# A change to a kernel

A Trainium2 kernel in raw Bass. Each change is traced through the code before it is run; then its result is given, and at the end why.

## The inputs

From the reference program:

~~~python
kernel_name = 'mk_cond_seq_d1_seqx_r4_f95b9b'
~~~

The reference program's inputs, by name, type and shape:

~~~text
x: float32 [64, 64, 256]
cond_1024: float32 [64, 256]
L0_cond_W_mod: float32 [256, 1536]
L0_cond_b_mod: float32 [1536]
L0_cond_W_qkv: float32 [256, 3072]
L0_cond_W_out: float32 [1024, 256]
L0_cond_b_out: float32 [256]
L0_cond_W1: float32 [256, 1024]
L0_cond_b1: float32 [1024]
L0_cond_W2: float32 [1024, 256]
L0_cond_b2: float32 [256]
~~~

## The kernel

This version passes the check below. Parts that the changes do not touch are left out, as marked.

~~~python
import concourse.bass as bass
from concourse import mybir
from contextlib import ExitStack
F32 = mybir.dt.float32
F32R = mybir.dt.float32r
ALU = mybir.AluOpType
ACT = mybir.ActivationFunctionType
AX = mybir.AxisListType
P = 128
BATCH, SEQ, DIM = 64, 64, 256
HEADS, DH = 16, 64
INNER = HEADS * DH
MLP = 1024
EPS = 1e-5
TILES = 2
TOK = TILES * P
NB = TOK // SEQ
STEPS = BATCH * SEQ // TOK
DC = DIM // P
PAIRS = HEADS // 2
MC = MLP // P
HALF = 512
HP = HALF // P
BLOCK = 32
SH1, SC1, SH2, SC2 = range(4)
UNITS = ["v0", "v1", "v2", "ln2t", "v3", "ln1t", "ff1_0", "ff1_1", "ff1_2", "ff1_3", "qk0", "qk1", "qk2", "qk3",
         "qk4", "qk5", "ff2_0", "o0", "ff2_1", "qk6", "qk7", "o1"]
BANK = {unit: i % 3 for i, unit in enumerate(UNITS)}
END_BANK = {"ln2t": 2, "ff1_0": 1, "ff1_1": 0, "ff1_2": 2, "ff1_3": 1, "ff2_0": 0, "ff2_1": 2}
class Turn:
    def __init__(self, made, before):
        self.made, self.before = made, before
        self.halves = None
def turns(engine, s):
    if isinstance(s, int):
        counts = [s - 1, s, s + 1, s + 2]
    else:
        counts = [engine.snap(s - 1), s, engine.snap(s + 1), engine.snap(s + 2)]
    return [Turn(counts[i + 1], counts[i]) for i in range(3)]
def count_halves(engine, s, this):
    this.halves = [2 * s + 1, 2 * s + 2] if isinstance(s, int) else [engine.snap(s * 2 + 1), engine.snap(s * 2 + 2)]
def hold(engine, sem, count):
    if not isinstance(count, int) or count > 0:
        engine.wait_ge(sem, count)
def apart(engine, passed, count):
    if not isinstance(count, int):
        engine.sem_inc(passed, 1)
def dit_block_kernel(nc, x, cond, w_mod, b_mod, w_qkv, w_out, b_out, w1, b1, w2, b2, out):
    ctx = ExitStack()
    with ctx:
        def sb(name, shape, dt=F32):
            return ctx.enter_context(nc.sbuf_tensor(name, shape, dt))
        def sem(name):
            return ctx.enter_context(nc.semaphore(name))
        def sems(name, n):
            return [sem(f"{name}{i}") for i in range(n)]
# ... lines 57 to 67 left out
        h1_hi, h1_lo = (sb(f"h1_{k}", [P, DC, TOK], F32R) for k in ("hi", "lo"))
        h2_hi, h2_lo = (sb(f"h2_{k}", [P, DC, TOK], F32R) for k in ("hi", "lo"))
        h1 = sb("h1", [P, DC, TOK])
        h2 = sb("h2", [P, DC, TOK])
        x_ln, xn1, x_res, xn2, gate1, gate2, o_buf, x2, y_buf = (
            sb(n, [P, TILES, DIM]) for n in
            ("x_ln", "xn1", "x_res", "xn2", "gate1", "gate2", "o_buf", "x2", "y_buf"))
        x2_last = xn1
        bout_bc = sb("bout_bc", [P, DIM])
        b2_bc = sb("b2_bc", [P, DIM])
        b1_col = sb("b1_col", [P, MC])
# ... lines 79 to 105 left out
        gate_rows = nc.dram_tensor("gate_rows", (BATCH, 2, DIM), F32, kind="Internal").ap()
        dense = [ctx.enter_context(nc.psum_tensor(f"dense{i}", [P, 2, TOK], F32)) for i in range(3)]
        s_ps = [ctx.enter_context(nc.psum_tensor(f"scores{i}", [P, HALF], F32)) for i in range(2)]
        pt_ps = ctx.enter_context(nc.psum_tensor("probs_t_ps", [P, HALF], F32))
        av_ps = [ctx.enter_context(nc.psum_tensor(f"att{i}", [P, HALF], F32)) for i in range(2)]
# ... lines 111 to 118 left out
        qk_done, ff1_done, ff2_done, o_done = sems("qk_done", 8), sems("ff1_done", 4), sems("ff2_done", 2), sems("o_done", 2)
# ... lines 120 to 122 left out
        h1_hi_made, h2_hi_made = sem("h1_hi_made"), sem("h2_hi_made")
# ... lines 124 to 128 left out
        o_biased, y_biased = sems("o_biased", 2), sems("y_biased", 2)
        var1_made, rstd1_made, var2_made, rstd2_made = sem("var1_made"), sem("rstd1_made"), sems("var2_made", 2), sems("rstd2_made", 2)
        norm_made, h1_made, h2_made = sems("norm_made", 4), sem("h1_made"), sem("h2_made")
# ... lines 132 to 135 left out
        PARTS = [(wqkv_hi[:, :, n:n + HALF], wqkv_lo[:, :, n:n + HALF], stage_q[:, :, n:n + HALF], stage_in[0], 16)
# ... lines 137 to 139 left out
        Q_PARTS, K_PARTS, V_PARTS = 2, 3, 4
# ... lines 141 to 148 left out
        SMALL = len(small_sources)
        OUT_PARTS, ALL_PARTS = V_PARTS + PAIRS // 2, len(PARTS)
        block = ctx.enter_context(nc.Block())
        @block.sync
        def _(sp):
# ... lines 154 to 156 left out
            def load_x(d, turn):
                hold(sp, xn1_made[1], turn.before)
                src = x_v[d] if isinstance(d, int) else x_v[bass.ds(d, 1), :, :, :].squeeze(0)
                sp.dma_start(x_ln[:, :, :], src).then_inc(x_in, 16)
# ... lines 161 to 165 left out
            def load_gate(tile, g, d, loaded):
                for b in range(2):
                    src = gates_v[d, b, g] if isinstance(d, int) else gates_v[bass.ds(d, 1), b, g, :, :].squeeze(0)
                    sp.dma_start(tile[SEQ * b:SEQ * (b + 1), :, :], src.partition_broadcast(SEQ)).then_inc(loaded, 16)
# ... lines 170 to 174 left out
            def load_small(i):
                if i >= 3:
                    sp.wait_ge(w_lo_made, V_PARTS + i - 2)
                sp.dma_start(PARTS[V_PARTS + i][2], small_sources[i]).then_inc(small_in[i % 3], 16)
# ... lines 179 to 190 left out
            load_x(1, Turn(2, 1))
            sp.dma_start(bout_bc[:, :], b_out.partition_broadcast(P)).then_inc(consts_in, 16)
            sp.dma_start(b2_bc[:, :], b2.partition_broadcast(P)).then_inc(consts_in, 16)
            sp.dma_start(b1_col[:, :], b1.rearrange("(m p) -> p m", p=P),
# ... lines 195 to 221 left out
        def _(pe):
# ... lines 223 to 231 left out
            def pe_mm(ps, a, b, start, stop):
                return nc.tensor.matmul(ps, a, b, start=start, stop=stop)
            def scores(t, half, this):
                hold(pe, sub_made[2 * (1 - t) + half], this.before if t == 0 else this.made)
                if half == 0 and t == 0:
                    for u in range(8):
                        pe.wait_ge(qk_made[u], this.made)
                apart(pe, pe_passed, this.made)
                for i in range(HP):
                    pair = HP * half + i
                    for b in range(2):
                        tok = slice(t * P + b * SEQ, t * P + (b + 1) * SEQ)
                        for h in range(2):
                            rows = slice(DH * h, DH * (h + 1))
                            last = pe_mm(s_ps[half][rows, i * P + b * SEQ:i * P + (b + 1) * SEQ],
                                         qk[rows, pair, tok], qk[rows, PAIRS + pair, tok], True, True)
                last.then_inc(s_done[2 * t + half], 1)
            def values(u, this):
                t, n = divmod(u, 2)
                bank = BANK[f"v{u}"]
                hold(pe, *drained[bank])
                if u == 0:
                    pe.wait_ge(h1_hi_made, this.made)
                    pe.wait_ge(h1_lo_made, this.made)
                tok, cols = slice(t * P, (t + 1) * P), slice(2 * INNER + n * HALF, 2 * INNER + (n + 1) * HALF)
                three_products(dense[bank][:, :, :].rearrange("p a b -> p (a b)"),
                               [(h1_hi[:, c, tok], h1_lo[:, c, tok], wqkv_hi[:, c, cols], wqkv_lo[:, c, cols])
                                for c in range(DC)], v_done[u])
                drained[bank] = (v_made[u], this.made)
            def transposed(xn, bank, made, done, turn, tiles=range(TILES)):
                hold(pe, *drained[bank])
                for t in tiles:
                    pe.wait_ge(made[t], turn.made)
                for t in tiles:
                    for c in range(DC):
                        last = nc.tensor.transpose(dense[bank][:, c, t * P:(t + 1) * P], xn[:, t, c * P:(c + 1) * P], ident[:, :])
                last.then_inc(done, 1)
            def rows1_transposed(nxt):
                transposed(xn1, BANK["ln1t"], xn1_made, ln1t_done, nxt)
                drained[BANK["ln1t"]] = (scaled1, nxt.made)
            def rows2_transposed(prev):
                transposed(xn2, BANK["ln2t"], xn2_made, ln2t_done, prev)
                drained[BANK["ln2t"]] = (scaled2, prev.made)
            def ff1(u, prev, banks=BANK, h2_parts=0):
                bank = banks[f"ff1_{u}"]
                hold(pe, *drained[bank])
                if u == 0:
                    pe.wait_ge(h2_hi_made, h2_parts or prev.made)
                    pe.wait_ge(h2_lo_made, h2_parts or prev.made)
                for j in range(2):
                    cols = slice((2 * u + j) * P, (2 * u + j + 1) * P)
                    three_products(dense[bank][:, j, :],
                                   [(w1_hi[:, c, cols], w1_lo[:, c, cols], h2_hi[:, c, :], h2_lo[:, c, :])
                                    for c in range(DC)], ff1_done[u] if j == 1 else None)
                drained[bank] = (gelu_made[u], prev.made)
            def project_qk(u, nxt):
                bank = BANK[f"qk{u}"]
                hold(pe, *drained[bank])
                if u == 0:
                    pe.wait_ge(h1_hi_made, nxt.made)
                    pe.wait_ge(h1_lo_made, nxt.made)
                for j in range(2):
                    cols = slice((2 * u + j) * P, (2 * u + j + 1) * P)
                    three_products(dense[bank][:, j, :],
                                   [(wqkv_hi[:, c, cols], wqkv_lo[:, c, cols], h1_hi[:, c, :], h1_lo[:, c, :])
                                    for c in range(DC)], qk_done[u] if j == 1 else None)
                drained[bank] = (qk_made[u], nxt.made)
            def transpose_probs(t, half, this):
                n = 2 * t + half
                if n == 0:
                    hold(pe, pt_made[3], this.before)
                else:
                    pe.wait_ge(pt_made[n - 1], this.made)
                pe.wait_ge(norm_made[n], this.made)
                for i in range(HP):
                    last = nc.tensor.transpose(pt_ps[:, i * P:(i + 1) * P], probs[:, t, half, i * P:(i + 1) * P], ident[:, :])
                last.then_inc(pt_done[n], 1)
            def attend(t, half, this):
                if half == 0:
                    for u in (2 * t, 2 * t + 1):
                        pe.wait_ge(v_made[u], this.made)
                hold(pe, att_lo_made[2 * (1 - t) + half], this.before if t == 0 else this.made)
                pe.wait_ge(pt_made[2 * t + half], this.made)
                apart(pe, pe_passed, this.made)
                for i in range(HP):
                    for h in range(2):
                        head = 2 * (HP * half + i) + h
                        last = pe_mm(av_ps[half][DH * h:DH * (h + 1), i * P:(i + 1) * P],
                                     v[:, t, head * DH:(head + 1) * DH],
                                     probs_t[:, half, i, h, :, :].rearrange("p b q -> p (b q)"), True, True)
                last.then_inc(av_done[2 * t + half], 1)
            def project_out(t, this):
                bank = BANK[f"o{t}"]
                hold(pe, *drained[bank])
                for half in range(2):
                    pe.wait_ge(att_hi_made[2 * t + half], this.made)
                    pe.wait_ge(att_lo_made[2 * t + half], this.made)
                three_products(dense[bank][:, 0, :],
                               [(att_hi[:, t, c, :], att_lo[:, t, c, :], wout_hi[:, c, :], wout_lo[:, c, :])
                                for c in range(PAIRS)], o_done[t])
                drained[bank] = (o_biased[t], this.made)
            def ff2(t, prev, banks=BANK, units=range(4)):
                bank = banks[f"ff2_{t}"]
                if units[0] == 0:
                    hold(pe, *drained[bank])
                tok = slice(t * P, (t + 1) * P)
                for u in units:
                    if t == 0:
                        pe.wait_ge(g_hi_made[u], prev.made)
                        pe.wait_ge(g_lo_made[u], prev.made)
                    three_products(dense[bank][:, 0, :],
                                   [(g_hi[:, m, tok], g_lo[:, m, tok], w2_hi[:, m, :], w2_lo[:, m, :])
                                    for m in (2 * u, 2 * u + 1)], ff2_done[t] if u == 3 else None, u == 0, u == 3)
                drained[bank] = (y_biased[t], prev.made)
            def split(parts):
                pe.wait_ge(w_hi_made, parts)
                pe.wait_ge(w_lo_made, parts)
            def left_by_step(prev, this):
                drained[BANK["o1"]] = (o_biased[1], prev.made)
                drained[BANK["qk6"]], drained[BANK["qk7"]] = (qk_made[6], this.made), (qk_made[7], this.made)
            def first_step():
                _, this, nxt = turns(pe, 0)
                split(V_PARTS)
                values(0, this)
                scores(0, 0, this)
                values(1, this)
                scores(0, 1, this)
                values(2, this)
                values(3, this)
                rows1_transposed(nxt)
                scores(1, 0, this)
                pe.wait_ge(mod_made, 4)
                pe.wait_ge(gates_made, 1)
                transpose_probs(0, 0, this)
                scores(1, 1, this)
                transpose_probs(0, 1, this)
                pe.wait_ge(filled, 5)
                attend(0, 0, this)
                attend(0, 1, this)
                project_qk(0, nxt)
                project_qk(1, nxt)
                transpose_probs(1, 0, this)
                project_qk(2, nxt)
                transpose_probs(1, 1, this)
                project_qk(3, nxt)
                attend(1, 0, this)
                project_qk(4, nxt)
                split(OUT_PARTS)
                project_out(0, this)
                attend(1, 1, this)
                for u in range(5, 8):
                    project_qk(u, nxt)
                project_out(1, this)
            def step(s):
                prev, this, nxt = turns(pe, s)
                left_by_step(prev, this)
                scores(0, 0, this)
                values(0, this)
                scores(0, 1, this)
                values(1, this)
                scores(1, 0, this)
                values(2, this)
                rows2_transposed(prev)
                scores(1, 1, this)
                values(3, this)
                rows1_transposed(nxt)
                for u in range(4):
                    ff1(u, prev)
                for u in range(3):
                    project_qk(u, nxt)
                attend(0, 0, this)
                project_qk(3, nxt)
                project_qk(4, nxt)
                attend(0, 1, this)
                project_qk(5, nxt)
                ff2(0, prev)
                project_out(0, this)
                attend(1, 0, this)
                ff2(1, prev)
                attend(1, 1, this)
                project_qk(6, nxt)
                project_qk(7, nxt)
                project_out(1, this)
            def last_step():
                prev, this, _ = turns(pe, STEPS - 1)
                left_by_step(prev, this)
                scores(0, 0, this)
                values(0, this)
                scores(0, 1, this)
                values(1, this)
                scores(1, 0, this)
                values(2, this)
                rows2_transposed(prev)
                scores(1, 1, this)
                values(3, this)
                transpose_probs(0, 0, this)
                ff1(0, prev)
                transpose_probs(0, 1, this)
                attend(0, 0, this)
                ff1(1, prev)
                attend(0, 1, this)
                transpose_probs(1, 0, this)
                ff1(2, prev)
                transpose_probs(1, 1, this)
                ff1(3, prev)
                attend(1, 0, this)
                attend(1, 1, this)
                project_out(0, this)
                project_out(1, this)
                ff2(0, prev)
                transposed(xn2, END_BANK["ln2t"], xn2_made, ln2t_done, this, range(0, 1))
                drained[END_BANK["ln2t"]] = (scaled2, this.made)
                ff2(1, prev, units=range(0, 2))
                transposed(xn2, END_BANK["ln2t"], xn2_made, ln2t_done, this, range(1, 2))
                drained[END_BANK["ln2t"]] = (scaled2, this.made + 1)
                ff2(1, prev, units=range(2, 4))
                for u in range(4):
                    ff1(u, this, END_BANK, this.made + 1)
                for t in range(TILES):
                    ff2(t, this, END_BANK)
            pe.wait_ge(ident_made, 1)
            pe.wait_ge(cond_in, 16)
            for c in range(DC):
                last = nc.tensor.transpose(s_ps[0][:, c * BATCH:(c + 1) * BATCH], c_in[:, c * P:(c + 1) * P], ident[0:BATCH, 0:BATCH])
            last.then_inc(c_t_done, 1)
            def modulation(ps, w):
                for m in range(2 * DC):
                    for kc in range(DC):
# ... lines 460 to 468 left out
            for u in range(4):
                if u % 2 == 0:
                    split(1 + u // 2)
                project_qk(u, first)
            pe.wait_ge(wmod2_in, 64)
            modulation(pt_ps, wmod2)
# ... lines 475 to 478 left out
            for u in range(4, 8):
                project_qk(u, first)
            first_step()
            split(ALL_PARTS)
# ... lines 483 to 486 left out
        def _(act):
            def copy_bank(dst, src, made):
                nc.scalar.activation(dst, src, ACT.Copy).then_inc(made, 1)
            def high_part(dst, src, whole_made, made, count, cols=slice(0, TOK)):
                act.wait_ge(whole_made, count)
                nc.scalar.activation(dst[:, :, cols], src[:, :, cols], ACT.Copy).then_inc(made, 1)
            def flat(ps):
                return ps[:, :, :].rearrange("p a b -> p (a b)")
            def exp(t, half, this):
                n = 2 * t + half
                act.wait_ge(sub_made[n], this.made)
                e = probs[:, t, half, :]
                nc.scalar.activation(e, e, ACT.Exp, scale=DH ** -0.5).then_inc(exp_made[n], 1)
            def take_v(u, this):
                act.wait_ge(v_done[u], this.made)
                t, n = divmod(u, 2)
                copy_bank(v[:, t, n * HALF:(n + 1) * HALF], flat(dense[BANK[f"v{u}"]]), v_made[u])
            def take_qk(u, nxt):
                act.wait_ge(qk_done[u], nxt.made)
                bank = BANK[f"qk{u}"]
                copy_bank(qk[:, 2 * u:2 * u + 2, :], dense[bank][:, :, :], qk_made[u])
            def gelus(u, prev, banks=BANK):
                act.wait_ge(ff1_done[u], prev.made)
                if u >= 2:
                    act.wait_ge(g_lo_made[u - 2], prev.made)
                for j in range(2):
                    m = 2 * u + j
                    last = nc.scalar.activation(gelu[:, u % 2, j * TOK:(j + 1) * TOK], dense[banks[f"ff1_{u}"]][:, j, :], ACT.Gelu,
                                                bias=b1_col[:, m:m + 1])
                last.then_inc(gelu_made[u], 1)
# ... lines 517 to 522 left out
                                                pt_ps[rows, :].rearrange("p (i h q) -> p i h q", i=HP, h=2), ACT.Copy)
                last.then_inc(pt_made[n], 1)
            def att_high(t, half, this):
                n = 2 * t + half
                act.wait_ge(av_done[n], this.made)
                copy_bank(att_hi[:, t, HP * half:HP * (half + 1), :], av_ps[half][:, :].rearrange("p (i q) -> p i q", i=HP),
                          att_hi_made[n])
            def scores_and_values(this, prev):
                take_v(0, this)
                exp(0, 0, this)
                take_v(1, this)
                exp(0, 1, this)
                take_v(2, this)
                exp(1, 0, this)
                high_part(h2_hi, h2, h2_made, h2_hi_made, prev.made)
                take_v(3, this)
            def first_step():
                _, this, nxt = turns(act, 0)
                take_v(0, this)
                exp(0, 0, this)
                split_high(V_PARTS + 3)
                take_v(1, this)
                exp(0, 1, this)
                take_v(2, this)
                split_high(V_PARTS + 4)
                take_v(3, this)
                split_high(V_PARTS + 5)
                act.wait_ge(w_lo_made, V_PARTS)
                take_pt(0, 0, this)
                exp(1, 0, this)
                take_pt(0, 1, this)
                high_part(h1_hi, h1, h1_made, h1_hi_made, nxt.made)
                exp(1, 1, this)
                split_high(V_PARTS + 6)
                att_high(0, 0, this)
                split_high(V_PARTS + 7)
                att_high(0, 1, this)
                split_high(V_PARTS + 8)
                take_qk(0, nxt)
                take_qk(1, nxt)
                take_pt(1, 0, this)
                take_qk(2, nxt)
                take_pt(1, 1, this)
                take_qk(3, nxt)
                split_high(V_PARTS + 9)
                att_high(1, 0, this)
                take_qk(4, nxt)
                split_high(V_PARTS + 10)
                att_high(1, 1, this)
                split_high(V_PARTS + 11)
                for u in range(5, 8):
                    take_qk(u, nxt)
            def step(s):
                prev, this, nxt = turns(act, s)
                scores_and_values(this, prev)
                exp(1, 1, this)
                gelus(0, prev)
                high_part(h1_hi, h1, h1_made, h1_hi_made, nxt.made)
                for u in range(1, 4):
                    gelus(u, prev)
                for u in range(3):
                    take_qk(u, nxt)
                att_high(0, 0, this)
                take_qk(3, nxt)
                take_qk(4, nxt)
                att_high(0, 1, this)
                take_qk(5, nxt)
                att_high(1, 0, this)
                att_high(1, 1, this)
                take_qk(6, nxt)
                take_qk(7, nxt)
            def last_step():
                prev, this, _ = turns(act, STEPS - 1)
                scores_and_values(this, prev)
                take_pt(0, 0, this)
                exp(1, 1, this)
                take_pt(0, 1, this)
                gelus(0, prev)
                gelus(1, prev)
                att_high(0, 0, this)
                att_high(0, 1, this)
                take_pt(1, 0, this)
                gelus(2, prev)
                take_pt(1, 1, this)
                gelus(3, prev)
                att_high(1, 0, this)
                att_high(1, 1, this)
                for t in range(TILES):
                    high_part(h2_hi, h2, h2_made, h2_hi_made, this.made + t, slice(t * P, (t + 1) * P))
                for u in range(4):
                    gelus(u, this, END_BANK)
            act.wait_ge(c_t_done, 1)
            nc.scalar.activation(c_exp, s_ps[0][:, 0:DC * BATCH], ACT.Exp, scale=-1.0).then_inc(c_exp_made, 1)
            first = Turn(1, 0)
            def split_high(i):
                hi, _, src, arrived, count = PARTS[i]
                act.wait_ge(arrived, count)
                nc.scalar.activation(hi, src, ACT.Copy).then_inc(w_hi_made, 1)
            for i in range(Q_PARTS):
                split_high(i)
            high_part(h1_hi, h1, h1_made, h1_hi_made, 1)
            split_high(Q_PARTS)
            take_qk(0, first)
            take_qk(1, first)
            split_high(K_PARTS)
            take_qk(2, first)
            take_qk(3, first)
            for i in range(3):
                take_qk(4 + i, first)
                split_high(V_PARTS + i)
            take_qk(7, first)
            act.wait_ge(consts_in, 48)
            first_step()
# ... lines 636 to 640 left out
        def _(dve):
            def heads(ap):
                return ap.rearrange("p (g k) -> p g k", k=SEQ)
            def by_row(ap):
                return ap.unsqueeze(2).to_broadcast([P, 2 * HP, SEQ])
            def maxima(t, half, this):
                n = 2 * t + half
                dve.wait_ge(s_done[n], this.made)
                nc.vector.tensor_reduce(row_max[:, t, half, :], heads(s_ps[half][:, :]), AX.X, ALU.max).then_inc(max_made[t], 1)
            def subtract(t, half, this):
                n = 2 * t + half
                dve.wait_ge(max_made[t], this.halves[half])
                nc.vector.tensor_tensor(heads(probs[:, t, half, :]), heads(s_ps[half][:, :]), by_row(row_max[:, t, half, :]),
                                        ALU.subtract).then_inc(sub_made[n], 1)
            def sums(t, half, this):
                n = 2 * t + half
                dve.wait_ge(exp_made[n], this.made)
                nc.vector.tensor_reduce(row_sum[:, t, half, :], heads(probs[:, t, half, :]), AX.X, ALU.add).then_inc(sum_made[t], 1)
                dve.wait_ge(sum_made[t], this.halves[half])
                nc.vector.reciprocal(row_inv[:, t, half, :], row_sum[:, t, half, :]).then_inc(inv_made[t], 1)
# ... lines 661 to 667 left out
            def normalise(src, t, mv, rstd, dst, made):
                nc.vector.tensor_scalar(dst[:, t, :], src[:, t, :], mv[:, t, 0:1], rstd[:, t:t + 1],
                                        ALU.subtract, ALU.mult).then_inc(made[t], 1)
            def ln1_stats(turn, loaded):
                dve.wait_ge(x_in, loaded)
                for t in range(TILES):
                    row_stats(x_ln, t, stats1, mv1, stats1_made, mv1_made if t == 1 else None, turn)
            def ln1_rows(turn):
                dve.wait_ge(rstd1_made, turn.made)
                for t in range(TILES):
                    normalise(x_ln, t, mv1, rstd1, xn1, xn1_made)
            def scale(bank, section, h, done, made, d, count, tiles=range(TILES)):
                dve.wait_ge(done, count)
                n, cols = 2 * len(tiles), slice(tiles[0] * P, (tiles[-1] + 1) * P)
                at_b = slice(d * NB + 2 * tiles[0], d * NB + 2 * tiles[0] + n) if isinstance(d, int) else bass.ds(d * NB, NB)
                nc.vector.tensor_tensor(h[:, :, cols].rearrange("p c (b k) -> p c b k", b=n),
                                        dense[bank][:, :, cols].rearrange("p c (b k) -> p c b k", b=n),
                                        mod_t[:, section, :, at_b].unsqueeze(3).to_broadcast([P, DC, n, SEQ]),
                                        ALU.mult).then_inc(made, 1)
            def scale1(d, nxt):
                scale(BANK["ln1t"], SC1, h1, ln1t_done, scaled1, d, nxt.made)
            def scale2(d, prev):
                scale(BANK["ln2t"], SC2, h2, ln2t_done, scaled2, d, prev.made)
            def scale_last(t, this):
                scale(END_BANK["ln2t"], SC2, h2, ln2t_done, scaled2, STEPS - 1, this.made + t, range(t, t + 1))
            def low_part(lo, src, hi, hi_made, made, count, cols=slice(0, TOK)):
                dve.wait_ge(hi_made, count)
                nc.vector.tensor_tensor(lo[:, :, cols], src[:, :, cols], hi[:, :, cols].bitcast(F32), ALU.subtract).then_inc(made, 1)
            def h1_low(nxt):
                low_part(h1_lo, h1, h1_hi, h1_hi_made, h1_lo_made, nxt.made)
            def h2_low(prev):
                low_part(h2_lo, h2, h2_hi, h2_hi_made, h2_lo_made, prev.made)
            def split_gelu(u, prev):
                dve.wait_ge(gelu_made[u], prev.made)
                g = gelu[:, u % 2, :].rearrange("p (a b) -> p a b", a=2)
                hi, lo = g_hi[:, 2 * u:2 * u + 2, :], g_lo[:, 2 * u:2 * u + 2, :]
                nc.vector.tensor_copy(hi, g).then_inc(g_hi_made[u], 1)
                dve.wait_ge(g_hi_made[u], prev.made)
                nc.vector.tensor_tensor(lo, g, hi.bitcast(F32), ALU.subtract).then_inc(g_lo_made[u], 1)
            def transpose_probs(t, half, h, this):
                if h == 0:
                    dve.wait_ge(norm_made[2 * t + half], this.made)
                    dve.wait_ge(av_done[2 * (1 - t) + half], this.before if t == 0 else this.made)
                    apart(dve, dve_passed, this.made)
                src = probs[:, t, half, :].rearrange("p (i n) -> p i n", i=HP)
                for q in range(0, SEQ, BLOCK):
                    for c in range(0, P, BLOCK):
                        last = nc.vector.transpose(probs_t[c:c + BLOCK, half, :, h, c // SEQ, q:q + BLOCK],
                                                   src[h * SEQ + q:h * SEQ + q + BLOCK, :, c:c + BLOCK])
                if h == 1:
                    last.then_inc(pt_made[2 * t + half], 1)
            def att_low(t, half, this):
                n = 2 * t + half
                dve.wait_ge(att_hi_made[n], this.made)
                pairs = slice(HP * half, HP * (half + 1))
                nc.vector.tensor_tensor(att_lo[:, t, pairs, :], av_ps[half][:, :].rearrange("p (i q) -> p i q", i=HP),
                                        att_hi[:, t, pairs, :].bitcast(F32), ALU.subtract).then_inc(att_lo_made[n], 1)
            def add_bias(t, bank, done, bias, dst, made, turn):
                dve.wait_ge(done[t], turn.made)
                nc.vector.tensor_tensor(dst[:, t, :], dense[bank][:, 0, :], bias[:, :], ALU.add).then_inc(made[t], 1)
            def ln2_stats(t, this, rows=x2):
                dve.wait_ge(x2_made[t], this.made)
                row_stats(rows, t, stats2, mv2, stats2_made, mv2_made[t], this)
            def ln2_rows(t, this, rows=x2):
                dve.wait_ge(rstd2_made[t], this.made)
                normalise(rows, t, mv2, rstd2, xn2, xn2_made)
            def project_biased(t, this):
                add_bias(t, BANK[f"o{t}"], o_done, bout_bc, o_buf, o_biased, this)
            def mlp_biased(t, prev, stores, banks=BANK):
                if t == 0:
                    dve.wait_ge(stored, stores)
                add_bias(t, banks[f"ff2_{t}"], ff2_done, b2_bc, y_buf, y_biased, prev)
            def gated_sum(t, buf, biased, gate, gated, addend, dst, made, turn):
                dve.wait_ge(biased[t], turn.made)
                nc.vector.tensor_tensor(buf[:, t, :], buf[:, t, :], gate[:, t, :], ALU.mult).then_inc(gated[t], 1)
                dve.wait_ge(gated[t], turn.made)
                nc.vector.tensor_tensor(dst[:, t, :], buf[:, t, :], addend[:, t, :], ALU.add).then_inc(made[t], 1)
            def split_low(i):
                dve.wait_ge(w_hi_made, i + 1)
                hi, lo, src, _, _ = PARTS[i]
                nc.vector.tensor_tensor(lo, src, hi.bitcast(F32), ALU.subtract).then_inc(w_lo_made, 1)
            def first_step():
                _, this, nxt = turns(dve, 0)
                count_halves(dve, 0, this)
                maxima(0, 0, this)
                subtract(0, 0, this)
                maxima(0, 1, this)
                subtract(0, 1, this)
                split_low(V_PARTS + 3)
                sums(0, 0, this)
                sums(0, 1, this)
                scale1(1, nxt)
                maxima(1, 0, this)
                subtract(1, 0, this)
                split_low(V_PARTS + 4)
                maxima(1, 1, this)
                subtract(1, 1, this)
                split_low(V_PARTS + 5)
                h1_low(nxt)
                sums(1, 0, this)
                sums(1, 1, this)
                split_low(V_PARTS + 6)
                att_low(0, 0, this)
                split_low(V_PARTS + 7)
                att_low(0, 1, this)
                for i in range(8, 10):
                    split_low(V_PARTS + i)
                att_low(1, 0, this)
                split_low(V_PARTS + 10)
                project_biased(0, this)
                att_low(1, 1, this)
                split_low(V_PARTS + 11)
                ln2_stats(0, this)
                ln2_rows(0, this)
                project_biased(1, this)
            def step(s):
                prev, this, nxt = turns(dve, s)
                count_halves(dve, s, this)
                stores, loads = dve.snap(s * 16), dve.snap(s * 16 + 32)
                maxima(0, 0, this)
                ln2_stats(1, prev)
                subtract(0, 0, this)
                ln2_rows(1, prev)
                maxima(0, 1, this)
                subtract(0, 1, this)
                sums(0, 0, this)
                ln1_stats(nxt, loads)
                maxima(1, 0, this)
                subtract(1, 0, this)
                scale2(dve.snap(s - 1), prev)
                sums(0, 1, this)
                ln1_rows(nxt)
                h2_low(prev)
                maxima(1, 1, this)
                subtract(1, 1, this)
                scale1(dve.snap(s + 1), nxt)
                sums(1, 0, this)
                transpose_probs(0, 0, 0, this)
                h1_low(nxt)
                split_gelu(0, prev)
                transpose_probs(0, 0, 1, this)
                split_gelu(1, prev)
                sums(1, 1, this)
                transpose_probs(0, 1, 0, this)
                split_gelu(2, prev)
                transpose_probs(0, 1, 1, this)
                split_gelu(3, prev)
                att_low(0, 0, this)
                att_low(0, 1, this)
                transpose_probs(1, 0, 0, this)
                transpose_probs(1, 0, 1, this)
                mlp_biased(0, prev, stores)
                transpose_probs(1, 1, 0, this)
                project_biased(0, this)
                transpose_probs(1, 1, 1, this)
                att_low(1, 0, this)
                ln2_stats(0, this)
                ln2_rows(0, this)
                mlp_biased(1, prev, stores)
                att_low(1, 1, this)
                project_biased(1, this)
            def last_step():
                prev, this, _ = turns(dve, STEPS - 1)
                count_halves(dve, STEPS - 1, this)
                maxima(0, 0, this)
                ln2_stats(1, prev)
                subtract(0, 0, this)
                ln2_rows(1, prev)
                maxima(0, 1, this)
                subtract(0, 1, this)
                sums(0, 0, this)
                maxima(1, 0, this)
                subtract(1, 0, this)
                sums(0, 1, this)
                scale2(STEPS - 2, prev)
                maxima(1, 1, this)
                subtract(1, 1, this)
                h2_low(prev)
                sums(1, 0, this)
                sums(1, 1, this)
                split_gelu(0, prev)
                split_gelu(1, prev)
                att_low(0, 0, this)
                att_low(0, 1, this)
                split_gelu(2, prev)
                split_gelu(3, prev)
                att_low(1, 0, this)
                att_low(1, 1, this)
                project_biased(0, this)
                ln2_stats(0, this, x2_last)
                project_biased(1, this)
                dve.wait_ge(gate1_in, 32 * STEPS)
                dve.wait_ge(xres_in, 16 * STEPS)
                gated_sum(1, o_buf, o_biased, gate1, o_gated, x_res, x2_last, x2_made, this)
                ln2_rows(0, this, x2_last)
                ln2_stats(1, this, x2_last)
                mlp_biased(0, prev, 16 * (STEPS - 1))
                scale_last(0, this)
                ln2_rows(1, this, x2_last)
                scale_last(1, this)
                for t in range(TILES):
                    low_part(h2_lo, h2, h2_hi, h2_hi_made, h2_lo_made, this.made + t, slice(t * P, (t + 1) * P))
                mlp_biased(1, prev, 16 * (STEPS - 1))
                for u in range(4):
                    split_gelu(u, this)
                mlp_biased(0, this, 16 * STEPS, END_BANK)
                mlp_biased(1, this, 16 * STEPS, END_BANK)
                dve.wait_ge(gate2_in, 32 * STEPS)
                gated_sum(1, y_buf, y_biased, gate2, y_gated, x2_last, y_buf, y_made, this)
            dve.wait_ge(c_exp_made, 1)
            nc.vector.tensor_scalar(c_exp, c_exp, 1.0, None, ALU.add).then_inc(silu_step, 1)
            dve.wait_ge(silu_step, 1)
            nc.vector.reciprocal(c_exp, c_exp).then_inc(silu_step, 1)
            dve.wait_ge(silu_step, 2)
            nc.vector.tensor_tensor(silu_flat, s_ps[0][:, 0:DC * BATCH], c_exp, ALU.mult).then_inc(silu_t_made, 1)
# ... lines 883 to 885 left out
            def modulation(section, col, ps):
                nc.vector.tensor_tensor(mod_t[:, section, :, :], ps.rearrange("p (c b) -> p c b", c=DC),
                                        bmod_col[:, col:col + DC].unsqueeze(2).to_broadcast([P, DC, BATCH]), ALU.add).then_inc(mod_made, 1)
# ... lines 889 to 920 left out
        def _(pool):
# ... lines 922 to 925 left out
            def ln1_root(turn):
                pool.wait_ge(mv1_made, turn.made)
                reciprocal_root(mv1[:, :, 1], var1[:, :], rstd1[:, :], var1_made, rstd1_made, turn.made, TILES)
            def ln2_root(t, turn):
                pool.wait_ge(mv2_made[t], turn.made)
                reciprocal_root(mv2[:, t, 1:2], var2[:, t:t + 1], rstd2[:, t:t + 1], var2_made[t], rstd2_made[t], turn.made, 1)
            def normalise_probs(t, half, this):
                pool.wait_ge(inv_made[t], this.halves[half])
                e = probs[:, t, half, :].rearrange("p (g k) -> p g k", k=SEQ)
                nc.gpsimd.tensor_tensor(e, e, row_inv[:, t, half, :].unsqueeze(2).to_broadcast([P, 2 * HP, SEQ]),
                                        ALU.mult).then_inc(norm_made[2 * t + half], 1)
# ... lines 937 to 943 left out
            def gated_sum(t, buf, biased, gate, gated, addend, dst, made, turn):
                pool.wait_ge(biased[t], turn.made)
                nc.gpsimd.tensor_tensor(buf[:, t, :], buf[:, t, :], gate[:, t, :], ALU.mult).then_inc(gated[t], 1)
                pool.wait_ge(gated[t], turn.made)
                nc.gpsimd.tensor_tensor(dst[:, t, :], buf[:, t, :], addend[:, t, :], ALU.add).then_inc(made[t], 1)
            def mlp_sum(t, turn, rows=x2):
                gated_sum(t, y_buf, y_biased, gate2, y_gated, rows, y_buf, y_made, turn)
            def attention_sum(t, turn, rows=x2):
                gated_sum(t, o_buf, o_biased, gate1, o_gated, x_res, rows, x2_made, turn)
            def shift1(d, nxt):
                shift(SH1, h1, scaled1, h1_made, d, nxt.made)
            def shift2(d, prev):
                shift(SH2, h2, scaled2, h2_made, d, prev.made)
            def first_step():
                _, this, nxt = turns(pool, 0)
                count_halves(pool, 0, this)
                normalise_probs(0, 0, this)
                normalise_probs(0, 1, this)
                shift1(1, nxt)
                normalise_probs(1, 0, this)
                normalise_probs(1, 1, this)
                pool.wait_ge(gate1_in, 32)
                pool.wait_ge(xres_in, 16)
                attention_sum(0, this)
                ln2_root(0, this)
                attention_sum(1, this)
            def step(s):
                prev, this, nxt = turns(pool, s)
                count_halves(pool, s, this)
                ln2_root(1, prev)
                normalise_probs(0, 0, this)
                ln1_root(nxt)
                shift2(pool.snap(s - 1), prev)
                normalise_probs(0, 1, this)
                shift1(pool.snap(s + 1), nxt)
                normalise_probs(1, 0, this)
                normalise_probs(1, 1, this)
                pool.wait_ge(gate2_in, pool.snap(s * 32))
                mlp_sum(0, prev)
                pool.wait_ge(gate1_in, pool.snap(s * 32 + 32))
                pool.wait_ge(xres_in, pool.snap(s * 16 + 16))
                attention_sum(0, this)
                ln2_root(0, this)
                mlp_sum(1, prev)
                attention_sum(1, this)
            def last_step():
                prev, this, _ = turns(pool, STEPS - 1)
                count_halves(pool, STEPS - 1, this)
                ln2_root(1, prev)
                normalise_probs(0, 0, this)
                shift2(STEPS - 2, prev)
                normalise_probs(0, 1, this)
                normalise_probs(1, 0, this)
                normalise_probs(1, 1, this)
                pool.wait_ge(gate1_in, 32 * STEPS)
                pool.wait_ge(xres_in, 16 * STEPS)
                attention_sum(0, this, x2_last)
                for t in range(TILES):
                    ln2_root(t, this)
                for t in range(TILES):
                    shift(SH2, h2, scaled2, h2_made, STEPS - 1, this.made + t, range(t, t + 1))
                pool.wait_ge(gate2_in, 32 * (STEPS - 1))
                for t in range(TILES):
                    mlp_sum(t, prev)
                pool.wait_ge(gate2_in, 32 * STEPS)
                mlp_sum(0, this, x2_last)
            nc.gpsimd.memset(ident[:, :], 0.0).then_inc(filled, 1)
            nc.gpsimd.memset(minus_half[:, :], -0.5).then_inc(filled, 1)
# ... lines 1012 to 1017 left out
            pool.wait_ge(mod_made, 2)
            shift1(0, first)
            ln1_root(Turn(2, 1))
            pool.wait_ge(rstd1_made, 2)
# ... lines 1022 to 1030 left out
_INS = ['x', 'cond_1024', 'L0_cond_W_mod', 'L0_cond_b_mod', 'L0_cond_W_qkv', 'L0_cond_W_out', 'L0_cond_b_out',
        'L0_cond_W1', 'L0_cond_b1', 'L0_cond_W2', 'L0_cond_b2']
def kernel(**inputs):
# ... lines 1034 to 1039 left out
    for name in _INS:
        a = _np.ascontiguousarray(inputs[name])
        arrays[f"in_{name}_dram"] = a
        args.append(nc.dram_tensor(f"in_{name}_dram", a.shape, _mybir.dt.from_np(a.dtype), kind="ExternalInput").ap())
    args.append(nc.dram_tensor("out_0_dram", (BATCH, SEQ, DIM), _mybir.dt.float32, kind="ExternalOutput").ap())
# ... lines 1045 to 1048 left out
~~~

## The check

Each version is built for the chip and then run in the instruction-level simulator with its race detector on. The run must end, and the outputs must be finite and agree with the reference within bounds. A version can fail by a data race, a semaphore race, a deadlock, NaN or inf, wrong values, a read of memory that it has not written, or a refusal by the build. The simulator fills memory that was never written with NaN and refuses most reads of bytes that still belong to an earlier tile. The race detector takes semaphore waits and drains, with what follows from them, as order. Queue order serves between TensorE's matmuls and transposes, except in the row-tile case below; on another engine it does not order a compute instruction's write after an earlier compute instruction's read, whatever the distance. It also counts as data races, when nothing orders them, two engines on one PSUM bank and 32-partition quadrant, reads included; two matmuls from different row tiles of one tiling mode into one bank and quadrant; and two Pool instructions in which different Q7 cores both read or both write the same 16 partitions, the cores being counted from each operand's start partition. A wait on an engine's compute instruction covers its earlier compute instructions. Most reads of SBUF or PSUM bytes last written under another tensor's name are refused, padding included.

## Change 1, to the kernel above

~~~diff
--- before.py
+++ after.py
@@ -23,10 +23,11 @@
 HP = HALF // P
 BLOCK = 32
 SH1, SC1, SH2, SC2 = range(4)
-UNITS = ["v0", "v1", "v2", "ln2t", "v3", "ln1t", "ff1_0", "ff1_1", "ff1_2", "ff1_3", "qk0", "qk1", "qk2", "qk3",
-         "qk4", "qk5", "ff2_0", "o0", "ff2_1", "qk6", "qk7", "o1"]
+UNITS = ["v0", "v1", "ln2t", "v2", "v3", "ln1t", "ff1_0", "ff1_1", "ff1_2", "ff1_3", "qk0", "qk1", "qk2", "qk3",
+         "qk4", "qk5", "ff2_0", "ff2_1", "o0", "qk6", "qk7", "o1"]
 BANK = {unit: i % 3 for i, unit in enumerate(UNITS)}
-END_BANK = {"ln2t": 2, "ff1_0": 1, "ff1_1": 0, "ff1_2": 2, "ff1_3": 1, "ff2_0": 0, "ff2_1": 2}
+END_BANK = {"ln2t": 1, "ff1_0": 2, "ff1_1": 0, "ff1_2": 1, "ff1_3": 2, "ff2_0": 0, "ff2_1": 1}
+LAST_BANK = {"o0": 1, "o1": 0, "ff2_0": 2, "ff2_1": 0}
 class Turn:
     def __init__(self, made, before):
         self.made, self.before = made, before
@@ -320,8 +321,8 @@
                                      v[:, t, head * DH:(head + 1) * DH],
                                      probs_t[:, half, i, h, :, :].rearrange("p b q -> p (b q)"), True, True)
                 last.then_inc(av_done[2 * t + half], 1)
-            def project_out(t, this):
-                bank = BANK[f"o{t}"]
+            def project_out(t, this, banks=BANK):
+                bank = banks[f"o{t}"]
                 hold(pe, *drained[bank])
                 for half in range(2):
                     pe.wait_ge(att_hi_made[2 * t + half], this.made)
@@ -389,9 +390,9 @@
                 values(0, this)
                 scores(0, 1, this)
                 values(1, this)
+                rows2_transposed(prev)
                 scores(1, 0, this)
                 values(2, this)
-                rows2_transposed(prev)
                 scores(1, 1, this)
                 values(3, this)
                 rows1_transposed(nxt)
@@ -400,16 +401,15 @@
                 for u in range(3):
                     project_qk(u, nxt)
                 attend(0, 0, this)
-                project_qk(3, nxt)
-                project_qk(4, nxt)
+                for u in range(3, 6):
+                    project_qk(u, nxt)
+                ff2(0, prev)
                 attend(0, 1, this)
-                project_qk(5, nxt)
-                ff2(0, prev)
+                ff2(1, prev)
                 project_out(0, this)
                 attend(1, 0, this)
-                ff2(1, prev)
+                project_qk(6, nxt)
                 attend(1, 1, this)
-                project_qk(6, nxt)
                 project_qk(7, nxt)
                 project_out(1, this)
             def last_step():
@@ -419,9 +419,9 @@
                 values(0, this)
                 scores(0, 1, this)
                 values(1, this)
+                rows2_transposed(prev)
                 scores(1, 0, this)
                 values(2, this)
-                rows2_transposed(prev)
                 scores(1, 1, this)
                 values(3, this)
                 transpose_probs(0, 0, this)
@@ -436,15 +436,15 @@
                 ff1(3, prev)
                 attend(1, 0, this)
                 attend(1, 1, this)
-                project_out(0, this)
-                project_out(1, this)
-                ff2(0, prev)
+                project_out(0, this, LAST_BANK)
+                project_out(1, this, LAST_BANK)
+                ff2(0, prev, LAST_BANK)
                 transposed(xn2, END_BANK["ln2t"], xn2_made, ln2t_done, this, range(0, 1))
                 drained[END_BANK["ln2t"]] = (scaled2, this.made)
-                ff2(1, prev, units=range(0, 2))
+                ff2(1, prev, LAST_BANK, range(0, 2))
                 transposed(xn2, END_BANK["ln2t"], xn2_made, ln2t_done, this, range(1, 2))
                 drained[END_BANK["ln2t"]] = (scaled2, this.made + 1)
-                ff2(1, prev, units=range(2, 4))
+                ff2(1, prev, LAST_BANK, range(2, 4))
                 for u in range(4):
                     ff1(u, this, END_BANK, this.made + 1)
                 for t in range(TILES):
@@ -532,9 +532,9 @@
                 exp(0, 0, this)
                 take_v(1, this)
                 exp(0, 1, this)
+                high_part(h2_hi, h2, h2_made, h2_hi_made, prev.made)
                 take_v(2, this)
                 exp(1, 0, this)
-                high_part(h2_hi, h2, h2_made, h2_hi_made, prev.made)
                 take_v(3, this)
             def first_step():
                 _, this, nxt = turns(act, 0)
@@ -583,13 +583,12 @@
                 for u in range(3):
                     take_qk(u, nxt)
                 att_high(0, 0, this)
-                take_qk(3, nxt)
-                take_qk(4, nxt)
+                for u in range(3, 6):
+                    take_qk(u, nxt)
                 att_high(0, 1, this)
-                take_qk(5, nxt)
                 att_high(1, 0, this)
+                take_qk(6, nxt)
                 att_high(1, 1, this)
-                take_qk(6, nxt)
                 take_qk(7, nxt)
             def last_step():
                 prev, this, _ = turns(act, STEPS - 1)
@@ -731,8 +730,8 @@
             def ln2_rows(t, this, rows=x2):
                 dve.wait_ge(rstd2_made[t], this.made)
                 normalise(rows, t, mv2, rstd2, xn2, xn2_made)
-            def project_biased(t, this):
-                add_bias(t, BANK[f"o{t}"], o_done, bout_bc, o_buf, o_biased, this)
+            def project_biased(t, this, banks=BANK):
+                add_bias(t, banks[f"o{t}"], o_done, bout_bc, o_buf, o_biased, this)
             def mlp_biased(t, prev, stores, banks=BANK):
                 if t == 0:
                     dve.wait_ge(stored, stores)
@@ -791,40 +790,40 @@
                 maxima(0, 1, this)
                 subtract(0, 1, this)
                 sums(0, 0, this)
+                scale2(dve.snap(s - 1), prev)
                 ln1_stats(nxt, loads)
                 maxima(1, 0, this)
                 subtract(1, 0, this)
-                scale2(dve.snap(s - 1), prev)
-                sums(0, 1, this)
+                h2_low(prev)
                 ln1_rows(nxt)
-                h2_low(prev)
                 maxima(1, 1, this)
                 subtract(1, 1, this)
                 scale1(dve.snap(s + 1), nxt)
+                sums(0, 1, this)
                 sums(1, 0, this)
                 transpose_probs(0, 0, 0, this)
                 h1_low(nxt)
                 split_gelu(0, prev)
+                split_gelu(1, prev)
                 transpose_probs(0, 0, 1, this)
-                split_gelu(1, prev)
+                split_gelu(2, prev)
+                split_gelu(3, prev)
                 sums(1, 1, this)
                 transpose_probs(0, 1, 0, this)
-                split_gelu(2, prev)
                 transpose_probs(0, 1, 1, this)
-                split_gelu(3, prev)
                 att_low(0, 0, this)
+                transpose_probs(1, 0, 0, this)
+                mlp_biased(0, prev, stores)
+                transpose_probs(1, 0, 1, this)
                 att_low(0, 1, this)
-                transpose_probs(1, 0, 0, this)
-                transpose_probs(1, 0, 1, this)
-                mlp_biased(0, prev, stores)
                 transpose_probs(1, 1, 0, this)
+                mlp_biased(1, prev, stores)
+                transpose_probs(1, 1, 1, this)
                 project_biased(0, this)
-                transpose_probs(1, 1, 1, this)
                 att_low(1, 0, this)
                 ln2_stats(0, this)
+                att_low(1, 1, this)
                 ln2_rows(0, this)
-                mlp_biased(1, prev, stores)
-                att_low(1, 1, this)
                 project_biased(1, this)
             def last_step():
                 prev, this, _ = turns(dve, STEPS - 1)
@@ -836,13 +835,13 @@
                 maxima(0, 1, this)
                 subtract(0, 1, this)
                 sums(0, 0, this)
+                scale2(STEPS - 2, prev)
+                sums(0, 1, this)
                 maxima(1, 0, this)
                 subtract(1, 0, this)
-                sums(0, 1, this)
-                scale2(STEPS - 2, prev)
+                h2_low(prev)
                 maxima(1, 1, this)
                 subtract(1, 1, this)
-                h2_low(prev)
                 sums(1, 0, this)
                 sums(1, 1, this)
                 split_gelu(0, prev)
@@ -853,21 +852,21 @@
                 split_gelu(3, prev)
                 att_low(1, 0, this)
                 att_low(1, 1, this)
-                project_biased(0, this)
+                project_biased(0, this, LAST_BANK)
                 ln2_stats(0, this, x2_last)
-                project_biased(1, this)
+                project_biased(1, this, LAST_BANK)
                 dve.wait_ge(gate1_in, 32 * STEPS)
                 dve.wait_ge(xres_in, 16 * STEPS)
                 gated_sum(1, o_buf, o_biased, gate1, o_gated, x_res, x2_last, x2_made, this)
                 ln2_rows(0, this, x2_last)
                 ln2_stats(1, this, x2_last)
-                mlp_biased(0, prev, 16 * (STEPS - 1))
+                mlp_biased(0, prev, 16 * (STEPS - 1), LAST_BANK)
                 scale_last(0, this)
                 ln2_rows(1, this, x2_last)
                 scale_last(1, this)
                 for t in range(TILES):
                     low_part(h2_lo, h2, h2_hi, h2_hi_made, h2_lo_made, this.made + t, slice(t * P, (t + 1) * P))
-                mlp_biased(1, prev, 16 * (STEPS - 1))
+                mlp_biased(1, prev, 16 * (STEPS - 1), LAST_BANK)
                 for u in range(4):
                     split_gelu(u, this)
                 mlp_biased(0, this, 16 * STEPS, END_BANK)
@@ -972,19 +971,19 @@
                 count_halves(pool, s, this)
                 ln2_root(1, prev)
                 normalise_probs(0, 0, this)
+                shift2(pool.snap(s - 1), prev)
                 ln1_root(nxt)
-                shift2(pool.snap(s - 1), prev)
+                shift1(pool.snap(s + 1), nxt)
                 normalise_probs(0, 1, this)
-                shift1(pool.snap(s + 1), nxt)
                 normalise_probs(1, 0, this)
                 normalise_probs(1, 1, this)
                 pool.wait_ge(gate2_in, pool.snap(s * 32))
                 mlp_sum(0, prev)
+                mlp_sum(1, prev)
                 pool.wait_ge(gate1_in, pool.snap(s * 32 + 32))
                 pool.wait_ge(xres_in, pool.snap(s * 16 + 16))
                 attention_sum(0, this)
                 ln2_root(0, this)
-                mlp_sum(1, prev)
                 attention_sum(1, this)
             def last_step():
                 prev, this, _ = turns(pool, STEPS - 1)
~~~

### Trace

1. Hunks in order.
- `UNITS`, `END_BANK`, `LAST_BANK`: ln2t goes before v2, ff2_1 before o0. These select dense PSUM banks; `LAST_BANK` is new.
- `project_out`: gains `banks`.
- PE `step`: `rows2_transposed` before scores(1,0); qk3 to qk5 together; ff2(0), attend(0,1), ff2(1), o0, attend(1,0), qk6, attend(1,1), qk7, o1.
- PE `last_step`: the same early transpose; o0, o1 and prev ff2 use `LAST_BANK`.
- ACT: h2_hi before take_v(2); qk3 to qk5 together; take_qk(6) before att_high(1,1).
- DVE `project_biased`: gains `banks`.
- DVE `step`: scale2, h2_low, sums(0,1), split_gelu, mlp_biased, att_low and transposes move.
- DVE `last_step`: scale2, sums(0,1) and h2_low move; `LAST_BANK` is passed.
- Pool `step`: shift2 before ln1_root, shift1 before normalise (0,1), mlp_sum(1) before attention_sum(0).
- No shape, buffer or semaphore is added.

2. Banks as index mod 3: v0 0, v1 1, ln2t 2, v2 0, v3 1, ln1t 2, ff1 0/1/2/0, qk0 to qk5 1/2/0/1/2/0, ff2_0 1, ff2_1 2, o0 0, qk6 1, qk7 2, o1 0. Each dense tensor is 2 x 256 x 4 = 2048 bytes, one bank. The new PE `step` issues units in exactly this order. Changed from before: v2 2 to 0, ln2t 0 to 2, o0 2 to 0, ff2_1 0 to 2.

3. Does every writer hold for the right reader? `drained[bank]` is updated by each unit as the code is traced. Middle trip: v0 holds o_biased[1] prev, v1 qk_made[6], ln2t qk_made[7], v2 v_made[0], v3 v_made[1], ln1t scaled2, ff1_0 v_made[2], ff1_1 v_made[3], ff1_2 scaled1, ff1_3 gelu 0, qk0 gelu 1, qk1 gelu 2, qk2 gelu 3. Then qk3 to qk5 hold qk0 to qk2, ff2_0 qk3, ff2_1 qk4, o0 qk5, qk6 y_biased[0], qk7 y_biased[1], o1 o_biased[0]. The loop ends with bank 0 = o1, 1 = qk6, 2 = qk7, which is what `left_by_step` states. Readers use `BANK[f"v{u}"]`, `BANK["ln2t"]` and the like, so both sides move together.

4. First step, which the diff does not reorder but whose banks changed. The prologue leaves qk5, qk6, qk7 as the last qk users of banks 0, 1, 2. values(2) now holds v_made[0]; rows1_transposed holds bank 2's qk7. o0 is in bank 0 after qk2, so qk5 now holds `(o_biased[0], 1)`. Can that be circular? DVE reaches project_biased(0) after att_low(1,0) and split_low(V_PARTS + 10). ACT issues att_high(1,0), take_qk(4), split_high(V_PARTS + 10) before any need for qk5. PE issues o0 and attend(1,1) before qk5. No ring: the bias add needs only work ahead of qk5. qk7 then holds qk4, o1 holds qk5. The final owners match `left_by_step`.

5. Loop deadlock, first half. DVE: maxima(0,0), stats and rows of prev tile 1, then sums(0,0) needs exp(0,0), which ACT issues second. scale2 needs `ln2t_done`: PE has scores(0,0), v0, scores(0,1), v1 before it, and needs xn2_made[1], already issued by DVE. maxima(1,0) needs scores(1,0), which waits sub_made[0], done. h2_low needs h2_hi, which ACT issues after exp(0,1); that needs shift2, which Pool issues after normalise(0,0), fed by sums(0,0). ln1_rows needs ln1_root, whose mv1 comes from the ln1_stats just before. maxima(1,1) needs v2 and scores(1,1); v2 needs only v_made[0]. scale1 needs v3 and xn1, both available.

6. Pool now issues shift1 before normalise(0,1), while DVE issues sums(0,1) after scale1. shift1 needs scaled1, issued before sums(0,1); nothing earlier on DVE needs norm_made[1]. The half counts stay `2 * s + 1`, then `2 * s + 2` on sum_made[0] and inv_made[0], since sums(0,0) still precedes sums(0,1). For s = 1 these are 3 and 4.

7. Loop, second half. split_gelu(1) before transpose(0,0,1): gelus(1) needs ff1_1 in bank 1 after v3, and ACT reaches it after h1_hi, fed by shift1. gelus(2) needs g_lo_made[0], gelus(3) g_lo_made[1]; both splits precede split_gelu(2). Transposes (0,1,*) finish before att_low(0,0), so pt_made[1] is ready for attend(0,1). attend(0,0) needs pt_made[0], done earlier.

8. mlp_biased(0) sits before transpose(1,0,1): ff2_0 needs qk3 drained and all gelu splits, not pt_made[2]. att_low(0,1) needs attend(0,1), behind ff2_0 only. mlp_biased(1) precedes transpose(1,1,1): ff2_1 is behind attend(0,1), with no need for pt_made[3]. project_biased(0) needs o0: att_lo_made[0] and [1] are issued. att_low(1,0) needs attend(1,0), with pt_made[2] ready. ACT's take_qk(6) needs y_biased[0], issued well before. att_high(1,1) needs pt_made[3] and att_lo_made[1], both issued. ln2_stats(0) needs Pool's attention_sum(0), behind mlp_sum(1), whose y_biased[1] DVE has issued. Every edge points back.

9. Pool's mlp_sum(1) now precedes the waits on gate1_in and xres_in. It needs gate2 at `s * 32`, already awaited before mlp_sum(0). The sync loop is left out; yet mlp_sum(1) takes no new load count, and y_made only comes earlier relative to x2_made.

10. WAR races on x2: mlp_sum(1) reads x2[1], attention_sum(1) later writes it. The write follows `pool.wait_ge(gated[t], ...)` on a later Pool multiply, and that wait covers the read. DVE's x2 reads in ln2_rows precede the o_biased add for the same tile, which Pool awaits. y_buf: the tile 0 add waits on `stored`, and tile 1 still follows it.

11. WAR on DVE's own buffers, since queue order does not serve there. probs_t: h == 0 waits av_done of the last reader. probs: subtract's maxima waits s_done, behind attends that awaited pt_made. h2: scale2 waits ln2t_done, behind ff1 of the earlier turn, which awaited h2_lo_made. xn2[0], written after att_low(1,1): scale2 had already awaited PE's transpose. h2_hi, written earlier by ACT: its chain through ln2t_done covers the former ff1 reads.

12. Bank conflicts in the attention PSUM: attend(1,0) and attend(1,1) hold att_lo_made[0] and [1]; the next attend(0,*) holds [2] and [3]. DVE's att_low waits att_hi, so ACT and DVE do not meet there.

13. Last step: v0 0, v1 1, ln2t 2, v2 0, v3 1, ff1 0/1/2/0. o0 in LAST bank 1 holds gelu 1, o1 in 0 holds gelu 3, ff2_0 in 2 holds gelu 2. The END transpose in bank 1 holds o_biased[0]; ff2_1 in 0 holds o_biased[1]; the second transpose holds scaled2 `this.made`. ff2_1 accumulates in bank 0 across that transpose in bank 1, so its partial sum is not touched; the Trainium skill (PSUM page) confines `first_mm` clearing to the written bank. Final ff1 units in 2/0/1/2 hold y_biased[0], y_biased[1], scaled2 + 1, gelu 0; final ff2 in 0/1 hold gelu 1 and gelu 2.

14. Readers: project_biased and prev mlp_biased pass `LAST_BANK`; scale_last, gelus and final mlp_biased use `END_BANK`. In mlp_biased the fourth argument is `banks`, in ff2 the third, so positions fit. Deadlock there: DVE's add of o1 precedes ln2_rows(0) and mlp_biased(0); scale_last(0) precedes the second transpose's need; scale_last(1) needs only half of ff2_1. h2_hi before take_v(2) needs shift2, after normalise(0,0) only. It closes.

15. Weighing: no fault stands. The riskiest new access is qk5 writing bank 0 after o0 in the first step, closed by `hold(pe, *drained[bank])` on o_biased[0]. What remains is the unseen sync loop. The forecast is a pass.

Verdict before the run: it passes the check (chance of passing: 89 in 100).

### Result

The version passed the check.

## Why change 1 passed

A near version deadlocked:

~~~text
DeadlockException: Deadlock detected!
simulate(): machine quiescent with 23 timeline(s) still parked — deadlock:
  core 0 I-1457: parked on SemWait { wait: SyncWait { sync_type: semaphore, id: 234, ant_name: Some("y_biased1"), wait_mode: sem_ge_imm, wait_value: Some(15), wait_reg: None }, receive_overhead_ns: 12 }
  core 0 I-153: parked on SemWait { wait: SyncWait { sync_type: semaphore, id: 253, ant_name: Some("y_made0"), wait_mode: sem_ge_imm, wait_value: Some(15), wait_reg: None }, receive_overhead_ns: 0 }
[cut]
~~~

From that version to this one (the hunks that bear on the fault; 5 others are left out):

~~~diff
--- before.py
+++ after.py
@@ -27,5 +27,6 @@
          "qk4", "qk5", "ff2_0", "ff2_1", "o0", "qk6", "qk7", "o1"]
 BANK = {unit: i % 3 for i, unit in enumerate(UNITS)}
-END_BANK = {"ln2t": 2, "ff1_0": 1, "ff1_1": 0, "ff1_2": 2, "ff1_3": 1, "ff2_0": 0, "ff2_1": 2}
+END_BANK = {"ln2t": 1, "ff1_0": 2, "ff1_1": 0, "ff1_2": 1, "ff1_3": 2, "ff2_0": 0, "ff2_1": 1}
+LAST_BANK = {"o0": 1, "o1": 0, "ff2_0": 2, "ff2_1": 0}
 class Turn:
     def __init__(self, made, before):
@@ -436,13 +437,13 @@
                 attend(1, 0, this)
                 attend(1, 1, this)
-                project_out(0, this)
-                project_out(1, this)
-                ff2(0, prev)
+                project_out(0, this, LAST_BANK)
+                project_out(1, this, LAST_BANK)
+                ff2(0, prev, LAST_BANK)
                 transposed(xn2, END_BANK["ln2t"], xn2_made, ln2t_done, this, range(0, 1))
                 drained[END_BANK["ln2t"]] = (scaled2, this.made)
-                ff2(1, prev, units=range(0, 2))
+                ff2(1, prev, LAST_BANK, range(0, 2))
                 transposed(xn2, END_BANK["ln2t"], xn2_made, ln2t_done, this, range(1, 2))
                 drained[END_BANK["ln2t"]] = (scaled2, this.made + 1)
-                ff2(1, prev, units=range(2, 4))
+                ff2(1, prev, LAST_BANK, range(2, 4))
                 for u in range(4):
                     ff1(u, this, END_BANK, this.made + 1)
~~~

The place most easily broken is the last step, where ff2_1 of the previous turn is cut in two around the second ln2 transpose. `ff2` ends every call, a partial one too, with `drained[bank] = (y_biased[t], prev.made)`, while `y_biased[1]` needs `ff2_done[1]`, which only unit 3 increments. The transpose between the halves must therefore use another bank. `LAST_BANK` puts ff2_1 in bank 0, and `END_BANK["ln2t"]` is 1, so the second transpose holds `(scaled2, this.made)`, which scale_last(0) supplies.

The near version kept `END_BANK["ln2t"]` at 2, while the new `UNITS` puts ff2_1 at index 17, bank 2. After units 0 and 1 the second transpose there holds `y_biased[1]` at `prev.made`. `STEPS` is 16, so that is 15, the value parked on `y_biased1`. Units 2 and 3 stand behind that wait on the same queue. That I-1457 is this TensorE wait is likely: Pool's `mlp_sum(1, prev)` has the same count, but stands behind the tile 1 shift, which likely waits for scale_last(1). That also explains `y_made0` stuck below 15. In the kernel before the change ff2_1 was at index 18, bank 0, apart from bank 2.

The deciding rule is the code's own `drained` bookkeeping; the message confirms it.

On a chip. No chip run of this version is shown, and a pass in the simulator leaves that open.

The trace in hindsight. The forecast was right. Step 13 decided it: with ff2_1 in bank 0 and the transposes in bank 1, "the second transpose holds scaled2 `this.made`", followed by step 14's "scale_last(1) needs only half of ff2_1". Recounted, the banks, holds and half counts agree with the code. 

Step 15 ranked qk5 after o0 as riskiest; the near run points instead to the split ff2_1, which step 13 had closed without naming the `drained` entry a partial call leaves. Step 9 rested on the left-out sync loop; the pass settles that doubt for the simulator.

To carry over. When a change renumbers rotating PSUM banks, recheck each accumulation issued in parts: where a partial call already records its reader as the bank's hold, as `drained` does here, work placed between the parts must not take the same bank, because its hold would wait for a reader that needs the later part.
